# A change to a kernel

A Trainium2 kernel in raw Bass. Each change is traced through the code before it is run; then its result is given, and at the end why.

## The inputs

The reference program's inputs, by name, type and shape:

~~~text
x: float32 [8192, 32]
src: int32 [262144]
dst: int32 [262144]
edge_attr_32: float32 [262144, 32]
edge_attr_4: float32 [262144, 4]
edge_type_64: int32 [262144]
edge_weight: float32 [262144]
L0_gnn_weight: float32 [64, 32, 32]
L3_gnn_W1: float32 [32, 64]
L3_gnn_b1: float32 [64]
L3_gnn_W2: float32 [64, 256]
L3_gnn_b2: float32 [256]
L3_gnn_si_w0: float32 [8, 8]
L3_gnn_si_w1: float32 [8, 8]
~~~

## The kernel

This version passes the check below. Parts that the changes do not touch are left out, as marked.

~~~python
from contextlib import ExitStack
import concourse.bass as bass
from concourse import mybir
P = 128
F = 32
TILES = 16
CHUNK = TILES * P
SLOTS = 4
GROUP = 4
MUL = 8
HALF = 1024
SLOT = 64
LANES = 4
SAMPLE = 4
STEP = 32
# ... lines 16 to 22 stand in the diff
ACT = mybir.ActivationFunctionType
F32 = mybir.dt.float32
# ... lines 25 to 27 left out
AX = mybir.AxisListType
# ... lines 29 to 32 left out
WN = 4 * MUL * MUL
# ... lines 34 to 44 left out
def build(nc, x, src, dst, edge_attr_32, edge_attr_4, edge_type_64, edge_weight, L0_gnn_weight,
          L3_gnn_W1, L3_gnn_b1, L3_gnn_W2, L3_gnn_b2, L3_gnn_si_w0, L3_gnn_si_w1, out):
    NODES = x.shape[0]
    EDGES = src.shape[0]
    RELS = L0_gnn_weight.shape[0]
    BLOCKS = NODES // P
    CHUNKS = EDGES // CHUNK
    COLS = CHUNKS * TILES
    ROUNDS = CHUNKS // SLOTS
    KT = COLS // P
    HIS = NODES // P
# ... lines 56 to 60 left out
    with ExitStack() as ctx:
        def sb(name, shape, dt=F32):
            return ctx.enter_context(nc.sbuf_tensor(name, shape, dt))
        def sem(name):
            return ctx.enter_context(nc.semaphore(name))
# ... lines 66 to 78 left out
        key_i = sb("key_i", [P, COLS], I32)
# ... lines 80 to 100 left out
        ident = sb("ident", [P, P])
# ... lines 102 to 108 left out
        idx = sb("idx", [P, SLOTS, TILES], I32)
# ... lines 110 to 126 left out
        found_row = sb("found_row", [1, P + 2])
        found_col = sb("found_col", [P, 1])
# ... lines 129 to 141 left out
        csr = cut((BLOCKS + 2) * SLOT * 2).bitcast(I32).rearrange("p (b k w) -> p b k w", k=SLOT, w=2)
        stage_w = [cut(HIS * STRIP_D).rearrange("p (h d) -> p h d", d=STRIP_D) for _ in range(2)]
        stage_c = [cut(HIS * STRIP_D // 2).bitcast(F16).rearrange("p (h d) -> p h d", d=STRIP_D) for _ in range(2)]
        half_cols = HALF_D * (P + 4 * HIS) // 2
        half_at = [table_out[:, :, :].rearrange("p a b -> p (a b)")[:, 0:half_cols], cut(half_cols)]
        assert taken[0] == ARENA - 2 * TILES * P
        def half_part(h, at, width):
# ... lines 149 to 156 stand in the diff
        step_lo = [a[:, 0:STEP * P // 2].bitcast(BF16).rearrange("p (g c j) -> p g c j", g=STEP // LANES, j=LANES)
                   for a in step_at]
        step_hi = [a[:, STEP * P // 2:].bitcast(BF16).rearrange("p (g c j) -> p g c j", g=STEP // LANES, j=LANES)
# ... lines 160 to 163 left out
        taken[0] = (BLOCKS + 2) * SLOT * 2
# ... lines 165 to 207 left out
        psum = ctx.enter_context(nc.psum_tensor("psum", [P, 8, 512], F32))
# ... lines 209 to 212 left out
        bank_slot = psum[:, 6, :]
# ... lines 214 to 237 left out
        slot_freed = sem("slot_freed")
# ... lines 239 to 242 left out
        idx_in = [sem(f"idx_in_{s}") for s in range(SLOTS)]
# ... lines 244 to 250 left out
        first_ready = sem("first_ready")
        packed = sem("packed")
# ... lines 253 to 264 stand in the diff
        c_stored = [sem("c_stored_0"), sem("c_stored_1")]
        found_ready = sem("found_ready")
        found_turned = sem("found_turned")
# ... lines 268 to 293 left out
        q_ready = sem("q_ready")
        half_a = sem("half_a")
        half_v = sem("half_v")
        folds = sem("folds")
        msg_ready = sem("msg_ready")
# ... lines 299 to 308 left out
        def numbers_at(eng, ap, least, most):
            return nc.values_load_multi_w_load_instructions(
                ap, [eng.engine], min_val=least, max_val=most,
                skip_runtime_bounds_check_because="worked out on the chip within these bounds")[1]
        def blocks_of(eng, c):
            return numbers_at(eng, meta[0:1, bass.ds(c, 1), :].rearrange("a c k -> a (c k)"), 0, BLOCKS)
        def is_dense(eng):
            return numbers_at(eng, dense_ok[0:1, 0:1], 0, 1)[0]
# ... lines 317 to 322 stand in the diff
            by_lane = lambda a: a.rearrange("(p e) -> p e", p=P)
            sp.dma_start(x_lin, x.rearrange("(p b) f -> p b f", p=P)).then_inc(x_lin_in, 16)
            sp.dma_start(dst_c, by_lane(dst)).then_inc(dst_c_in, 16)
            sp.dma_start(src_c, by_lane(src)).then_inc(edges_c, 16)
            sp.dma_start(w_c, by_lane(edge_weight.bitcast(I32))).then_inc(edges_c, 16)
            sp.dma_start(cols3_of(dst_i), edge_cols(dst)).then_inc(loaded, 16)
            sp.dma_start(cols3_of(src_i), edge_cols(src)).then_inc(loaded, 16)
            sp.dma_start(cols3(key_i), edge_cols(edge_type_64)).then_inc(loaded, 16)
            sp.dma_start(xn[:, :, :], node_rows(x)).then_inc(x_loaded, 16)
            sp.wait_ge(packed, 3)
            sp.dma_start(records[0:EDGES, :].rearrange("(p e) w -> p e w", p=P), rec).then_inc(records_out, 16)
            sp.dma_start(records[EDGES:, :], pad[:, :].bitcast(I32)).then_inc(records_out, 16)
            sp.wait_ge(zeroed, 1)
            for q in range(4):
                sp.dma_start(w1[F * q:F * q + F, 0:HID], L3_gnn_W1).then_inc(w3_loaded, 16)
                sp.dma_start(w_self[F * q:F * q + MUL, 0:MUL], L3_gnn_si_w0).then_inc(w3_loaded, 16)
                for m in range(3):
                    sp.dma_start(w_self[F * q + MUL + m:F * q + F:3, MUL + m:F:3], L3_gnn_si_w1, allow_slow_non_contiguous=True
                                 ).then_inc(w3_loaded, 16)
            sp.dma_start(bias1[0:HID, :], L3_gnn_b1.rearrange("(h a) -> h a", a=1)).then_inc(w3_loaded, 16)
            sp.dma_start(w2_raw[0:HID, :], L3_gnn_W2).then_inc(w3_loaded, 16)
# ... lines 344 to 359 stand in the diff
                                         ).then_inc(edges_in[s], 16)
                            sp.dma_start(sh[:, s, :, :].rearrange("p j f -> p (j f)"),
# ... lines 362 to 368 stand in the diff
                for k in range(2):
                    sp.wait_ge(stored[k], 16 * (CHUNKS // 2))
            def load_strips(l):
                matrix, his = ((adj, SUPER), (counts, 2 * SUPER))[l - 1]
                parts = HIS // his
                for n in range(SUPERS * parts):
                    strip, part_hi = n // parts, n % parts
                    if n >= LOADS:
                        sp.wait_ge(strip_used[l - 1], n - LOADS + 1)
                    elif l == 2:
                        sp.wait_ge(strip_used[0], SUPERS * SUPER - LOADS + n + 1)
# ... lines 380 to 389 left out
            with sp.Else():
                strips_stored(w_stored)
                strips_stored(c_stored)
                sp.dma_start(cols3_of(weight), edge_cols(edge_weight)).then_inc(weight_in, 16)
# ... lines 394 to 397 left out
        def _(pool):
# ... lines 399 to 402 left out
            pool.iota(dst_of[:, :], [[P, BLOCKS + 2]], base=0, channel_multiplier=1).then_inc(iota_done, 1)
            pool.wait_ge(first_ready, 1)
            pool.wait_ge(records_out, 32)
            for b in range(BLOCKS):
                pool.indirect_dma_start(
                    csr[:, b, :, :].rearrange("p k w -> p (k w)"), None, records,
                    bass.IndirectOffsetOnAxis(ap=first_at[:, b:b + 1], axis=0)).then_inc(csr_in, 16)
            for k in range(2):
                pool.wait_ge(table_stored[k], 16 * (BLOCKS // TABLE_GROUP))
            due = [pool.alloc_register(f"idx_due_{s}") for s in range(SLOTS)]
            for s in range(SLOTS):
                pool.reg_mov(due[s], 16)
# ... lines 415 to 422 stand in the diff
                            pool.indirect_dma_start(
                                gathered[:, s, j, :], None, rows[l],
                                bass.IndirectOffsetOnAxis(ap=idx[:, s, j:j + 1], axis=0),
# ... lines 426 to 434 left out
        def _(act):
# ... lines 436 to 440 left out
            for k in range(4):
                act.wait_ge(x_turned, k + 1)
                act.copy(table_xT[:, 512 * k:512 * k + 512], psum[:, 4 + k, :]).then_inc(xT_ready, 1)
# ... lines 444 to 468 left out
            def onehots(l, c, s):
                act.wait_ge(windows_done[l], c + 1)
                for j in range(TILES):
                    a = act.activation(onehot[:, s % 2, j, :], iota1[:, :], ACT.Square, scale=-1.0,
                                       bias=key_all[:, bass.ds(c * TILES + j, 1)])
# ... lines 474 to 479 left out
            act.reg_mov(squares, 1)
            def strip_rows(c, s, due, stored):
# ... lines 482 to 507 stand in the diff
            dense = is_dense(act)
            def strip_sums(l, parts):
                for n in range(SUPERS):
# ... lines 511 to 514 left out
                    for q in range(2):
                        a = act.copy(
                            strip_sum[0:lanes].rearrange("p (q a s d) -> p q a s d", q=2, a=2, s=SLOTS)[:, q],
# ... lines 518 to 524 stand in the diff
                strip_sums(1, HIS // SUPER)
            with act.Else():
# ... lines 527 to 529 left out
            with act.If(dense):
                strip_sums(2, HIS // (2 * SUPER))
# ... lines 532 to 538 stand in the diff
                act.wait_ge(x_turned, g + 5)
                act.wait_ge(self_made, g + 1)
                act.copy(group_xT[:, :], bank_t[:, 0:P]).then_inc(xT_ready, 1)
            def hidden_units(c, s):
                act.wait_ge(edges_turned, c + 1)
                act.wait_ge(hidden_made, c * GROUP + 1)
                act.copy(edge_T[:, :], bank_t).then_inc(edge_T_ready, 1)
# ... lines 546 to 562 left out
                    scale_rows(c + 1, (s + 1) % SLOTS, it if s + 1 < SLOTS else it + 1)
                onehots(3, c, s)
# ... lines 565 to 571 stand in the diff
                beside(CHUNKS - SLOTS + s, s, ROUNDS - 1, following=s + 1 < SLOTS)
            normalise(3)
            act.wait_ge(rows_out[3], 16)
        @block.tensor
        def _(pe):
# ... lines 577 to 584 left out
            def table_group(g):
                for n in range(4):
                    for h in range(2):
# ... lines 588 to 590 left out
                        for q in (2 * h, 2 * h + 1):
                            mm = pe.matmul(psum[:, q, :], table_xT[F * q:F * q + F, P * g:P * g + P],
                                           rel_w[F * q:F * q + F, 512 * n:512 * n + 512],
                                           start=True, stop=True, tile_position=(F * q, 0))
                        mm.then_inc(table_mm, 1)
# ... lines 596 to 599 left out
            def turn_ranges():
                pe.wait_ge(setup, SETUP_MINMAX)
                pe.transpose(psum[:, 5, 0:P], dst_min[:, :], ident[:, :]).then_inc(turned, 1)
                pe.transpose(psum[:, 6, 0:P], dst_max[:, :], ident[:, :]).then_inc(turned, 1)
                pe.wait_ge(setup, SETUP_COL)
                pe.transpose(psum[0:1, 5, 0:P], col_min[:, 0:1], ident[:, :]).then_inc(turned, 1)
                pe.transpose(psum[0:1, 6, 0:P], col_min[:, 1:2], ident[:, :]).then_inc(turned, 1)
                pe.wait_ge(setup, SETUP_ROW)
                pe.matmul(psum[:, 5, 0:P], ones[:, :], row_min[0:1, 0, :], start=True, stop=True).then_inc(turned, 1)
            def count_step(m):
                pe.wait_ge(step_ready, m + 1)
                for u in range(STEP):
                    mm = pe.matmul(psum[:, 7, 0:HIS], step_lo[m % 2][:, u // LANES, :, u % LANES],
                                   step_hi[m % 2][:, u // LANES, :, u % LANES],
                                   start=(m == 0 and u == 0), stop=(m == STEPS - 1 and u == STEP - 1))
                mm.then_inc(step_used, 1)
            def sum_before():
                pe.wait_ge(hist, 1)
                pe.matmul(psum[0:HIS, 4, 0:1], sums[:, :], one_col[:, :], start=True, stop=True).then_inc(prefix, 1)
# ... lines 619 to 633 left out
            def scatter(l, s, tiles):
                for j in tiles:
                    message = msg[:, s % 2, j, :] if l == 3 else gathered[:, s, j, :]
                    mm = pe.matmul(bank_s[:, 0:message.shape[-1]], onehot[:, s % 2, j, :], message,
                                   start=(j == 0), stop=(j == TILES - 1))
                return mm
            extras = pe.alloc_register("pe_extras")
            pe.reg_mov(extras, 0)
# ... lines 642 to 648 stand in the diff
                        scatter(l, s, range(TILES)).then_inc(extra["scattered"], 1)
                        pe.wait_ge(extra["added"], n + 1)
                        pe.reg_add(extras, extras, 1)
            def scatter_chunk(l, c, s, rows_due):
                pe.wait_ge(rows_in[l][s], rows_due)
                if l == 1:
                    pe.wait_ge(weighted, c + 1)
                pe.wait_ge(onehot_ready[l], c + 1)
# ... lines 657 to 720 stand in the diff
            def dense_strips(l, his):
                parts = HIS // his
                lanes = P if l == 1 else 3 * F
                banks = 2 * l - 2
                def turn_strip(n):
# ... lines 726 to 728 left out
                    for q in range(4):
                        mm = pe.matmul(psum[:, 4 + banks + n % 2, F * q:F * q + F], strip_sum[0:lanes, P * q:P * q + P],
                                       stack[0:lanes, :], start=True, stop=True)
                    mm.then_inc(strip_turned[l - 1], 1)
                for n in range(SUPERS):
                    if n >= 2:
                        pe.wait_ge(strip_out[l - 1], n - 1)
                    for m in range(parts):
# ... lines 737 to 741 left out
                        for k in range(his):
                            hi = his * m + k
                            if l == 1:
                                g = hi % 4
                                mm = pe.matmul(psum[F * g:F * g + F, banks + n % 2, :].rearrange("p (s d) -> p s d", d=STRIP_D),
                                               xn[:, hi, :], by_hi[:, k, :, :], start=(hi < 4), stop=(hi >= HIS - 4),
                                               tile_position=(0, F * g))
                            else:
                                mm = pe.matmul(psum[0:lanes, banks + n % 2, :].rearrange("p (s d) -> p s d", d=STRIP_D),
                                               x_parts[:, hi, :, :].rearrange("p k f -> p (k f)"), by_hi[:, k, :, :],
                                               start=(hi == 0), stop=(hi == HIS - 1))
                        mm.then_inc(strip_used[l - 1], 1)
# ... lines 754 to 766 left out
                dense_strips(2, 2 * SUPER)
# ... lines 768 to 774 stand in the diff
                pe.wait_ge(xT_ready, g + 5)
                pe.wait_ge(self_added, g + 1)
                for q in range(4):
                    mm = pe.matmul(psum[:, q, 0:F], group_xT[F * q:F * q + F, :], w_self[F * q:F * q + F, :],
                                   start=True, stop=True, tile_position=(F * q, 0))
                mm.then_inc(self_made, 1)
            pe.wait_ge(self_added, BLOCKS // 4 + 1)
# ... lines 782 to 789 left out
            def hidden_units(c):
                pe.wait_ge(edge_T_ready, c + 2)
                for q in range(GROUP):
                    pe.wait_ge(hidden_ready, c * GROUP + (q + 1))
                    pe.matmul(bank_h[q % 2][0:HID + 1, :], w1[F * q:F * q + F, :], edge_T[F * q:F * q + F, :],
                              start=True, stop=True, tile_position=(F * q, 0)).then_inc(hidden_made, 1)
            def edge_weights(c, s, g):
# ... lines 797 to 799 left out
                for q in range(GROUP):
                    mm = pe.matmul(pair[g % 2][:, WN * q:WN * q + WN], hidden[:, s % 2, q, P * g:P * g + P], w2[:, :],
                                   start=True, stop=True)
                mm.then_inc(w_made, 1)
            def chunk3(c, s, it, prev=True, following=True):
                if following:
                    turn_edges(c + 1, (s + 1) % SLOTS, it if s + 1 < SLOTS else it + 1)
                for g in range(GROUP):
# ... lines 808 to 810 left out
                    if prev and g >= 1:
                        if g == 1:
                            pe.wait_ge(onehot_ready[3], c)
                            pe.wait_ge(msg_ready, c * GROUP + 1)
                            pe.wait_ge(added[3], c)
                        mm = scatter(3, (s - 1) % SLOTS, (range(5), range(5, 11), range(11, TILES))[g - 1])
                if prev:
                    mm.then_inc(scattered[3], 1)
                    scatter_extra(3, c - 1, (s - 1) % SLOTS)
            turn_edges(0, 0, 0)
# ... lines 821 to 827 stand in the diff
                chunk3(CHUNKS - SLOTS + s, s, ROUNDS - 1, following=s + 1 < SLOTS)
            pe.wait_ge(onehot_ready[3], CHUNKS)
            pe.wait_ge(msg_ready, CHUNKS * GROUP + 1)
            pe.wait_ge(added[3], CHUNKS)
            scatter(3, SLOTS - 1, range(TILES)).then_inc(scattered[3], 1)
            scatter_extra(3, CHUNKS - 1, SLOTS - 1)
        @block.vector
        def _(dve):
            chain = [0]
            def link(ins):
                chain[0] += 1
                ins.then_inc(setup, 1)
                dve.wait_ge(setup, chain[0])
# ... lines 841 to 844 left out
            dve.memset(bias1[:, :], 1.0)
# ... lines 846 to 852 stand in the diff
            link(dve.tensor_copy(iota1[:, :], iota_i[:, :]))
            link(dve.tensor_copy(part[:, :], part_i[:, :]))
            link(dve.tensor_scalar(part1[:, :], part[:, :], 1.0, None, ALU.add))
            dve.tensor_scalar(ident[:, :], iota1[:, :], part1[:, 0:1], None, ALU.is_equal).then_inc(ident_done, 1)
            made = [0]
            def pack_link(ins):
                made[0] += 1
                ins.then_inc(csr_setup, 1)
                dve.wait_ge(csr_setup, made[0])
# ... lines 862 to 895 left out
            dve.scalar_tensor_tensor(key_i[:, :], src_i, float(RELS), key_i[:, :], ALU.mult,
                                     ALU.add).then_inc(keys_ready, 1)
# ... lines 898 to 944 left out
            def normalise(l):
# ... lines 946 to 961 left out
                dve.tensor_reduce(st1[:, :], sq[:, :, :], AX.X, ALU.add).then_inc(std_done, 1)
# ... lines 963 to 966 left out
            dve.wait_ge(table_mm, 2 * BLOCKS)
            link(dve.memset(acc[:, :, :], 0.0))
            def slots_made(ins, due):
                ins.then_inc(slots, 1)
                dve.wait_ge(slots, due)
# ... lines 972 to 985 left out
            def take_slots(turn, due):
                dve.wait_ge(slots_turned, turn)
                w_slot = bank_slot[:, 2 * P:3 * P]
                slots_made(dve.tensor_copy(slot_T[:, 0, :], bank_slot[:, 0:P]), due(1))
                slots_made(dve.tensor_copy(slot_T[:, 1, :], bank_slot[:, P:2 * P]), due(2))
                slots_made(dve.tensor_copy(slot_T[:, 2, :], w_slot), due(3))
                slots_made(dve.tensor_tensor(slot_w[:, 0, :], w_slot, slot_T[:, 2, :], ALU.subtract), due(4))
                slots_made(dve.tensor_copy(slot_T[:, 3, :], slot_w[:, 0, :]), due(5))
                slots_made(dve.tensor_tensor(slot_w[:, 1, :], slot_w[:, 0, :], slot_T[:, 3, :], ALU.subtract), due(6))
                slots_made(dve.tensor_copy(slot_T[:, 4, :], slot_w[:, 1, :]), due(7))
            def half_strip(s, h, due, made):
                wide = lambda k, n: slot_T[:, k, 32 * s + HALF_D * h:32 * s + HALF_D * h + HALF_D].rearrange(
# ... lines 998 to 1004 stand in the diff
                                  ALU.is_equal).then_inc(half_ready, 1)
                dve.tensor_tensor(oh_hi[h], over(iota_hi, HIS), wide(1, HIS), ALU.is_equal).then_inc(hi_made, 1)
                dve.wait_ge(hi_made, made)
                for x in range(3):
                    last = dve.tensor_tensor(oh_w[h][x], oh_hi[h], wide(2 + x, HIS), ALU.mult)
                last.then_inc(half_ready, 1)
# ... lines 1011 to 1018 left out
            def add_window(l, b0, c, before, fold, folded_sem, done):
                if l == 3:
# ... lines 1021 to 1025 left out
                    dve.wait_ge(fold, before + 1)
                    dve.tensor_tensor(folded[:, MUL:F], folded_q[:, :], bank_s[:, MA:MQ], ALU.add
                                      ).then_inc(folded_sem, 1)
                    dve.wait_ge(folded_sem, before + 1)
# ... lines 1030 to 1034 left out
            def add_chunk(l, c, s):
                first_block, second_block, end_block = blocks_of(dve, c)
# ... lines 1037 to 1039 left out
                with dve.If(second_block < end_block):
                    cols = bass.ds(c * TILES, TILES)
                    dve.wait_ge(added[l], c + 2)
# ... lines 1043 to 1049 stand in the diff
                        dve.tensor_scalar(window[:, :], window[:, :], float(P), None, ALU.add
                                          ).then_inc(extra["moved"], 1)
# ... lines 1052 to 1055 left out
                        dve.tensor_scalar(mod1[:, :], mod_out[:, :], 1.0, None, ALU.add).then_inc(extra["mod1"], 1)
# ... lines 1057 to 1073 left out
                        if l < 3:
                            dve.sem_inc(extra["fold"], 1)
                            dve.sem_inc(extra["folded"], 1)
                        dve.wait_ge(extra["added"], n + 1)
                        dve.reg_add(extras, extras, 1)
                if l < 3:
                    dve.sem_inc(slot_freed, 1)
                dve.sem_inc(windows_done[l], 1)
            def scatter_layer(l):
                def weigh(c, s, rows_due):
                    dve.wait_ge(rows_in[l][s], rows_due)
# ... lines 1085 to 1127 stand in the diff
            def take_strips(l):
                for n in range(SUPERS):
                    dve.wait_ge(strip_turned[l - 1], n + 1)
                    dve.tensor_copy(acc[:, 4 * n:4 * n + 4, :].rearrange("p b f -> p (b f)"),
                                    psum[:, 2 + 2 * l + n % 2, 0:P]).then_inc(strip_added[l - 1], 1)
                dve.wait_ge(strip_added[l - 1], SUPERS)
                dve.sem_inc(slot_freed, CHUNKS)
# ... lines 1135 to 1143 left out
            with dve.If(dense):
                dve.wait_ge(x_ready, 2)
                link(dve.tensor_copy(x_parts[:, :, 0, :], xn[:, :, :]))
                link(dve.tensor_tensor(rest, xn[:, :, :], x_parts[:, :, 0, :], ALU.subtract))
                link(dve.tensor_copy(x_parts[:, :, 1, :], rest))
                link(dve.tensor_tensor(rest, rest, x_parts[:, :, 1, :], ALU.subtract))
                dve.tensor_copy(x_parts[:, :, 2, :], rest).then_inc(parts_ready, 1)
                take_strips(2)
            with dve.Else():
                scatter_layer(2)
# ... lines 1154 to 1160 stand in the diff
            def messages(c, s, it):
                dve.wait_ge(rows_in[3][s], it * (16 * TILES) + 16 * TILES)
# ... lines 1163 to 1169 left out
                dve.tensor_reduce(zs[:, :, 0:MUL], cprod[:, :, :, :], AX.X, ALU.add).then_inc(c_ready, 1)
                dve.wait_ge(c_ready, c + 1)
                dve.wait_ge(z_scaled, c + 1)
                for g in range(GROUP):
# ... lines 1174 to 1179 left out
                    dve.wait_ge(q_ready, group + 1)
                    dve.tensor_tensor(prod_q[:, :, :, :], split(w[:, :, A_END:Q_END], MUL),
                                      over_o(gathered[:, s, tiles, 0:MUL], MUL), ALU.mult).then_inc(pq_ready, 1)
                    dve.wait_ge(half_a, group + 1)
                    dve.tensor_tensor(prod_a[:, :, :, :], split(w[:, :, 0:A_END], 2 * MUL),
                                      over_o(zs[:, tiles, 0:2 * MUL], 2 * MUL), ALU.mult).then_inc(a_ready, 1)
                    dve.wait_ge(half_v, group + 1)
# ... lines 1187 to 1193 left out
                    dve.wait_ge(msg_ready, group + 1)
                    dve.tensor_reduce(q_sum[:, :, :], prod_q[:, :, :, :], AX.X, ALU.add).then_inc(q_ready, 1)
                    dve.wait_ge(a_ready, group + 1)
                    dve.tensor_tensor(split(to[:, :, 0:MA], MUL), prod_a[:, :, :, 0:MUL], prod_a[:, :, :, MUL:],
                                      ALU.add).then_inc(half_a, 1)
                    dve.wait_ge(pair_free, group + 3)
                    half = prod_v[:, :, :, :, :].rearrange("p j m o i -> p j (m o) i")
                    dve.tensor_tensor(split(to[:, :, MQ:MSG], 4), half[:, :, :, 0:4], half[:, :, :, 4:8], ALU.add
                                      ).then_inc(half_v, 1)
                    dve.wait_ge(q_ready, group + 2)
                    dve.tensor_tensor(split(to[:, :, MA:MQ], 3),
                                      q_sum[:, :, :].unsqueeze(3).to_broadcast([P, GROUP, MUL, 3]),
                                      sh1[:, tiles].unsqueeze(2).to_broadcast([P, GROUP, MUL, 3]), ALU.mult
                                      ).then_inc(msg_ready, 1)
            def release(c):
                dve.wait_ge(msg_ready, c * GROUP + (GROUP + 1))
                dve.sem_inc(z_free, 1)
                dve.sem_inc(slot_freed, 1)
            messages(0, 0, 0)
            release(0)
            for s in range(1, SLOTS):
# ... lines 1215 to 1221 stand in the diff
                    release(it * SLOTS + s)
            add_chunk(3, CHUNKS - 1, SLOTS - 1)
            dve.wait_ge(added[3], CHUNKS + 1)
# ... lines 1225 to 1241 left out
~~~

## The check

Each version is built for the chip and then run in the instruction-level simulator with its race detector on. The run must end, and the outputs must be finite and agree with the reference within bounds. A version can fail by a data race, a semaphore race, a deadlock, NaN or inf, wrong values, a read of memory that it has not written, or a refusal by the build. The simulator fills memory that was never written with NaN and refuses most reads of bytes that still belong to an earlier tile.

## Change 1, to the kernel above

~~~diff
--- before.py
+++ after.py
@@ -16,7 +16,8 @@
 BITS = 13
 STRIP_D = 64
 HALF_D = 16
-GROUP_D = 8
+GROUP_D = 4
+GROUPS = 8
 SUPER = 8
 LOADS = 6
 ALU = mybir.AluOpType
@@ -149,8 +150,10 @@
             a = half_at[h][:, at * HALF_D // 2:(at + width) * HALF_D // 2].bitcast(BF16)
             return a.rearrange("p (g c j) -> p g c j", g=HALF_D // LANES, j=LANES)
         oh_lo = [half_at[h][:, 0:HALF_D * P // 2].bitcast(BF16).rearrange("p (d c) -> p d c", c=P) for h in range(2)]
-        oh_hi = [half_part(h, P, HIS) for h in range(2)]
-        oh_w = [[half_part(h, P + HIS * (x + 1), HIS) for x in range(3)] for h in range(2)]
+        oh_both = [half_part(h, P, 2 * HIS) for h in range(2)]
+        oh_hi = [a[:, :, HIS:2 * HIS, :] for a in oh_both]
+        oh_w = [[oh_both[h][:, :, 0:HIS, :], half_part(h, P + 2 * HIS, HIS), half_part(h, P + 3 * HIS, HIS)]
+                for h in range(2)]
         taken[0] = 0
         step_cols = STEP * (P + HIS) // 2
         step_at = [cut(step_cols) for _ in range(2)]
@@ -253,12 +256,12 @@
         records_out = sem("records_out")
         csr_in = sem("csr_in")
         slots = sem("slots")
+        turn_due = sem("turn_due")
         slots_turned = sem("slots_turned")
         slot_sums = sem("slot_sums")
         half_ready = sem("half_ready")
         hi_made = sem("hi_made")
-        w_strip = sem("w_strip")
-        c_strip = sem("c_strip")
+        strip_made = sem("strip_made")
         w_out = sem("w_out")
         c_out = sem("c_out")
         w_stored = [sem("w_stored_0"), sem("w_stored_1")]
@@ -317,6 +320,8 @@
         SLOT_LINKS, TAKE_LINKS = 8, 7
         def load_slot(l, n):
             return (n + (0 if l == 1 else SUPERS * SUPER)) % LOADS
+        def looped(eng, first, end):
+            return nc.Fori(first, end, engines=bass.OrderedEngineSet([eng.engine]), hint_back_edge=True)
         block = ctx.enter_context(nc.Block())
         @block.sync
         def _(sp):
@@ -344,16 +349,12 @@
             sp.dma_start(w2_raw[HID:HID + 1, :], L3_gnn_b2.rearrange("(a n) -> a n", a=1)).then_inc(w3_loaded, 16)
             src_cols = edge_cols(src)
             def stage(l):
-                with sp.Fori(0, ROUNDS) as it:
+                with looped(sp, 0, ROUNDS) as it:
                     for s in range(SLOTS):
                         c = it * SLOTS + s
                         sp.wait_ge(slot_freed, it * SLOTS + (l * CHUNKS + s + 1))
-                        if l == 0:
-                            sp.dma_start(idx[:, s, :], key_i[:, bass.ds(it * (SLOTS * TILES) + s * TILES, TILES)]
-                                         ).then_inc(idx_in[s], 16)
-                        else:
-                            sp.dma_start(idx[:, s, :], src_cols[:, bass.ds(c, 1), :].rearrange("p c j -> p (c j)")
-                                         ).then_inc(idx_in[s], 16)
+                        sp.dma_start(idx[:, s, :], src_cols[:, bass.ds(c, 1), :].rearrange("p c j -> p (c j)")
+                                     ).then_inc(idx_in[s], 16)
                         if l == 3:
                             sp.dma_start(edge_in[:, s, :, :].rearrange("p j f -> p (j f)"),
                                          edge_rows[bass.ds(c, 1), :, :].rearrange("c p k -> p (c k)")
@@ -362,7 +363,10 @@
                                          sh_rows[bass.ds(c, 1), :, :].rearrange("c p k -> p (c k)")
                                          ).then_inc(edges_in[s], 16)
             sp.wait_ge(keys_ready, 1)
-            stage(0)
+            with looped(sp, 0, CHUNKS // 2) as it:
+                for s in range(2):
+                    sp.wait_ge(slot_freed, it * 2 + (s + SLOTS - 1))
+                    sp.dma_start(idx[:, s, :], key_i[:, bass.ds(it * (2 * TILES) + s * TILES, TILES)]).then_inc(idx_in[s], 16)
             sp.wait_ge(dense_known, 1)
             dense = is_dense(sp)
             def strips_stored(stored):
@@ -415,8 +419,9 @@
             def gather(l):
                 if l >= 1:
                     pool.wait_ge(rows_out[l - 1], 16)
-                with pool.Fori(0, ROUNDS) as it:
-                    for s in range(SLOTS):
+                slots_used = 2 if l == 0 else SLOTS
+                with looped(pool, 0, CHUNKS // slots_used) as it:
+                    for s in range(slots_used):
                         pool.wait_ge(idx_in[s], pool.snap(due[s]))
                         pool.reg_add(due[s], due[s], 16)
                         for j in range(TILES):
@@ -482,26 +487,25 @@
                 if stored is not None:
                     act.wait_ge(w_stored[s % 2], stored)
                     act.wait_ge(c_stored[s % 2], stored)
-                for n in range(4):
+                for n in range(GROUPS):
                     at = GROUP_D * n
                     w_to = stage_w[s % 2].rearrange("p h (a d) -> p a h d", a=2)[:, :, :, at:at + GROUP_D]
                     c_to = stage_c[s % 2].rearrange("p h (a d) -> p a h d", a=2)[:, :, :, at:at + GROUP_D]
-                    made = lambda bank: psum[:, bank:bank + 2, :].rearrange("p a (d h) -> p a h d", h=HIS)
-                    act.wait_ge(w_strip, due(n + 1))
-                    act.copy(w_to, made(2 * (n % 2))).then_inc(w_out, 1)
-                    act.wait_ge(c_strip, due(n + 1))
-                    act.copy(c_to, made(4)).then_inc(c_out, 1)
-                act.wait_ge(w_out, due(4 + 2))
+                    made = psum[:, 2 * (n % 2):2 * (n % 2) + 2, :].rearrange("p a (d k h) -> p k a h d", k=2, h=HIS)
+                    act.wait_ge(strip_made, due(n + 1))
+                    act.copy(w_to, made[:, 0]).then_inc(w_out, 1)
+                    act.copy(c_to, made[:, 1]).then_inc(c_out, 1)
+                act.wait_ge(w_out, due(GROUPS + 2))
                 act.dma_start(adj[bass.ds(c, 1)].rearrange("a p h d -> p (a h) d"), stage_w[s % 2]).then_inc(w_stored[s % 2], 16)
-                act.wait_ge(c_out, due(4 + 1))
+                act.wait_ge(c_out, due(GROUPS + 2))
                 act.dma_start(counts[bass.ds(c, 1)].rearrange("a p h d -> p (a h) d"), stage_c[s % 2]).then_inc(c_stored[s % 2], 16)
             for k in range(2):
                 act.wait_ge(table_stored[k], 16 * (BLOCKS // TABLE_GROUP))
             for s in range(SLOTS):
-                strip_rows(s, s, lambda n: 4 * s + n, 16 * (s // 2) if s >= 2 else None)
-            with act.Fori(1, ROUNDS) as it:
+                strip_rows(s, s, lambda n: GROUPS * s + n, 16 * (s // 2) if s >= 2 else None)
+            with looped(act, 1, ROUNDS) as it:
                 for s in range(SLOTS):
-                    strip_rows(it * SLOTS + s, s, lambda n: it * (4 * SLOTS) + (4 * s + n),
+                    strip_rows(it * SLOTS + s, s, lambda n: it * (GROUPS * SLOTS) + (GROUPS * s + n),
                                it * (8 * SLOTS) + 16 * (s // 2))
             normalise(0)
             act.wait_ge(dense_known, 1)
@@ -518,7 +522,7 @@
                             psum[0:lanes, 2 * l - 2 + n % 2, :].rearrange("p (q s a d) -> p q a s d", q=2, a=2, s=SLOTS)[:, q])
                     a.then_inc(strip_out[l - 1], 1)
             def gathered_onehots(l):
-                with act.Fori(0, ROUNDS) as it:
+                with looped(act, 0, ROUNDS) as it:
                     for s in range(SLOTS):
                         onehots(l, it * SLOTS + s, s)
             with act.If(dense):
@@ -532,7 +536,7 @@
             with act.Else():
                 gathered_onehots(2)
             normalise(2)
-            with act.Fori(0, BLOCKS // 4) as g:
+            with looped(act, 0, BLOCKS // 4) as g:
                 act.wait_ge(x_turned, g + 4)
                 act.copy(group_x[:, :], xn[:, bass.ds(g * 4, 4), :].rearrange("p b f -> p (b f)")
                          ).then_inc(x_staged, 1)
@@ -565,7 +569,7 @@
             act.wait_ge(w3_ready, 1)
             hidden_units(0, 0)
             scale_rows(0, 0, 0)
-            with act.Fori(0, ROUNDS - 1) as it:
+            with looped(act, 0, ROUNDS - 1) as it:
                 for s in range(SLOTS):
                     beside(it * SLOTS + s, s, it)
             for s in range(SLOTS):
@@ -642,7 +646,7 @@
             def scatter_extra(l, c, s):
                 _, second_block, end_block = blocks_of(pe, c)
                 with pe.If(second_block < end_block):
-                    with pe.Fori(second_block, end_block):
+                    with looped(pe, second_block, end_block):
                         n = pe.snap(extras)
                         pe.wait_ge(extra["onehot"], n + 1)
                         pe.wait_ge(added[l], c + 2)
@@ -657,64 +661,50 @@
                 pe.wait_ge(added[l], c + 1)
                 scatter(l, s, range(TILES)).then_inc(scattered[l], 1)
             def turn_slots(due):
-                pe.wait_ge(slots, due)
+                pe.wait_ge(turn_due, due)
                 for k in range(3):
                     t = pe.transpose(bank_slot[:, P * k:P * k + P],
                                      slot_f[:, k, :, :].rearrange("p a k -> p (a k)"), ident[:, :])
                 t.then_inc(slots_turned, 1)
-            def strip_half(s, h, due):
-                pe.wait_ge(half_ready, due(2 * h + 2))
-                for n in range(2 * h, 2 * h + 2):
+            def strip_half(h, due, ready):
+                pe.wait_ge(half_ready, ready(2 * h + 2))
+                for n in range(4 * h, 4 * h + 4):
                     r = n % 2
                     pe.wait_ge(w_out, due(n + 1))
+                    pe.wait_ge(c_out, due(n + 1))
                     for i in range(GROUP_D):
-                        u = GROUP_D * r + i
+                        u = GROUP_D * (n - 4 * h) + i
                         g, j = u // LANES, u % LANES
                         for x in range(3):
                             for a in range(2):
                                 rows_of = slice(SLOT * a, SLOT * a + SLOT)
-                                mm = pe.matmul(psum[:, 2 * r + a, HIS * i:HIS * i + HIS], oh_lo[h][rows_of, u, :],
-                                               oh_w[h][x][rows_of, g, :, j], start=(i == 0 and x == 0),
-                                               stop=(i == GROUP_D - 1 and x == 2), tile_position=(SLOT * a, 0),
-                                               skip_group_check=True)
-                    mm.then_inc(w_strip, 1)
-                    pe.wait_ge(c_out, due(n + 1))
-                    for i in range(GROUP_D):
-                        u = GROUP_D * r + i
-                        g, j = u // LANES, u % LANES
-                        for a in range(2):
-                            rows_of = slice(SLOT * a, SLOT * a + SLOT)
-                            mm = pe.matmul(psum[:, 4 + a, HIS * i:HIS * i + HIS], oh_lo[h][rows_of, u, :],
-                                           oh_hi[h][rows_of, g, :, j], start=(i == 0), stop=(i == GROUP_D - 1),
-                                           tile_position=(SLOT * a, 0), skip_group_check=True)
-                    mm.then_inc(c_strip, 1)
-            turn_slots(SLOT_LINKS)
-            for s in range(SLOTS):
-                due = lambda n: 4 * s + n
-                if s > 0:
-                    scatter_chunk(0, s - 1, s - 1, 16 * TILES)
-                strip_half(s, 0, due)
-                if s > 0:
-                    scatter_extra(0, s - 1, s - 1)
-                strip_half(s, 1, due)
-                if s == 1:
-                    turn_slots(SLOT_LINKS * 2 + TAKE_LINKS)
-            with pe.Fori(1, ROUNDS) as it:
-                for s in range(SLOTS):
-                    due = lambda n: it * (4 * SLOTS) + (4 * s + n)
-                    scatter_chunk(0, it * SLOTS + (s - 1), (s - 1) % SLOTS,
-                                  it * (16 * TILES) + 16 * TILES if s > 0 else it * (16 * TILES))
-                    strip_half(s, 0, due)
-                    scatter_extra(0, it * SLOTS + (s - 1), (s - 1) % SLOTS)
-                    strip_half(s, 1, due)
-                    if s == 1:
-                        turn_slots(it * (SLOT_LINKS + TAKE_LINKS) + (SLOT_LINKS * 2 + TAKE_LINKS))
-            scatter_chunk(0, CHUNKS - 1, SLOTS - 1, 16 * TILES * ROUNDS)
-            scatter_extra(0, CHUNKS - 1, SLOTS - 1)
+                                both = oh_both[h] if x == 0 else oh_w[h][x]
+                                mm = pe.matmul(psum[:, 2 * r + a, 2 * HIS * i:2 * HIS * i + both.shape[2]],
+                                               oh_lo[h][rows_of, u, :], both[rows_of, g, :, j],
+                                               start=(i == 0 and x == 0), stop=(i == GROUP_D - 1 and x == 2),
+                                               tile_position=(SLOT * a, 0), skip_group_check=True)
+                    mm.then_inc(strip_made, 1)
+            def strip_chunk(c, s, due, ready, rows_due):
+                if rows_due is not None:
+                    scatter_chunk(0, c - 1, 1 - s, rows_due)
+                strip_half(0, due, ready)
+                if rows_due is not None:
+                    scatter_extra(0, c - 1, 1 - s)
+                strip_half(1, due, ready)
+            turn_slots(1)
+            for c in range(2):
+                strip_chunk(c, c, lambda n: GROUPS * c + n, lambda n: 4 * c + n, 16 * TILES if c > 0 else None)
+            with looped(pe, 1, CHUNKS // 2) as it:
+                turn_slots(it + 1)
+                for s in range(2):
+                    strip_chunk(it * 2 + s, s, lambda n: it * (2 * GROUPS) + (GROUPS * s + n),
+                                lambda n: it * 8 + (4 * s + n), it * (16 * TILES) + 16 * TILES * s)
+            scatter_chunk(0, CHUNKS - 1, 1, 16 * TILES * (CHUNKS // 2))
+            scatter_extra(0, CHUNKS - 1, 1)
             pe.wait_ge(found_ready, 1)
-            pe.transpose(psum[0:1, 0, 0:P], found_col[:, :], ident[:, :]).then_inc(found_turned, 1)
+            pe.transpose(bank_slot[0:1, 0:P], found_col[:, :], ident[:, :]).then_inc(found_turned, 1)
             def scatter_layer(l):
-                with pe.Fori(0, ROUNDS) as it:
+                with looped(pe, 0, ROUNDS) as it:
                     for s in range(SLOTS):
                         scatter_chunk(l, it * SLOTS + s, s, it * (16 * TILES) + 16 * TILES)
                         scatter_extra(l, it * SLOTS + s, s)
@@ -768,7 +758,7 @@
             with pe.Else():
                 scatter_layer(2)
             pe.wait_ge(w3_ready, 1)
-            with pe.Fori(0, BLOCKS // 4) as g:
+            with looped(pe, 0, BLOCKS // 4) as g:
                 pe.wait_ge(x_staged, g + 1)
                 pe.wait_ge(xT_ready, g + 4)
                 pe.transpose(bank_t[:, 0:P], group_x[:, :], ident[:, :]).then_inc(x_turned, 1)
@@ -821,7 +811,7 @@
             hidden_units(0)
             for s in range(SLOTS):
                 chunk3(s, s, 0, prev=s > 0)
-            with pe.Fori(1, ROUNDS - 1) as it:
+            with looped(pe, 1, ROUNDS - 1) as it:
                 for s in range(SLOTS):
                     chunk3(it * SLOTS + s, s, it)
             for s in range(SLOTS):
@@ -846,7 +836,7 @@
             dve.memset(w_self[:, :], 0.0).then_inc(zeroed, 1)
             for start, n in ((slot_freed, SLOTS), (z_free, 2), (pair_free, 2), (hidden_ready, 2), (hidden_made, 1),
                              (edge_T_ready, 1), (self_made, 1), (self_added, 1), (w_made, 2 * GROUP),
-                             (msg_ready, 1), (q_ready, 1), (half_a, 1), (half_v, 1), (w_out, 2), (c_out, 1),
+                             (msg_ready, 1), (q_ready, 1), (half_a, 1), (half_v, 1), (w_out, 2), (c_out, 2),
                              *((a, 1) for a in added), *((w, 2) for w in windows_done)):
                 dve.sem_inc(start, n)
             dve.wait_ge(iota_done, 4)
@@ -998,7 +988,7 @@
                     "p (g j) -> p g j", j=LANES).unsqueeze(2).to_broadcast([P, HALF_D // LANES, n, LANES])
                 over = lambda a, n: a.unsqueeze(1).to_broadcast([P, HALF_D // LANES, n, LANES])
                 if due is not None:
-                    dve.wait_ge(c_strip, due)
+                    dve.wait_ge(strip_made, due)
                 first_d = 32 * s + HALF_D * h
                 dve.tensor_tensor(oh_lo[h], iota_c[:, :].unsqueeze(1).to_broadcast([P, HALF_D, P]),
                                   slot_T[:, 0, first_d:first_d + HALF_D].unsqueeze(2).to_broadcast([P, HALF_D, P]),
@@ -1043,7 +1033,7 @@
                     dve.tensor_copy(window[:, :], base[:, bass.ds(c, 1)]).then_inc(extra["window"], 1)
                     dve.reg_add(extra_chunks, extra_chunks, 1)
                     nth = dve.snap(extra_chunks)
-                    with dve.Fori(second_block, end_block) as b0:
+                    with looped(dve, second_block, end_block) as b0:
                         n = dve.snap(extras)
                         dve.wait_ge(extra["window"], nth)
                         dve.tensor_copy(mod_i[:, :], dst_f[:, cols]).then_inc(extra["whole"], 1)
@@ -1085,43 +1075,49 @@
                     dve.tensor_tensor(gathered[:, s, :, :], gathered[:, s, :, :],
                                       weight[:, bass.ds(c * TILES, TILES)].unsqueeze(2).to_broadcast([P, TILES, F]),
                                       ALU.mult).then_inc(weighted, 1)
-                with dve.Fori(0, ROUNDS) as it:
+                with looped(dve, 0, ROUNDS) as it:
                     for s in range(SLOTS):
                         if l == 1:
                             weigh(it * SLOTS + s, s, it * (16 * TILES) + 16 * TILES)
                         add_chunk(l, it * SLOTS + s, s)
                 dve.wait_ge(added[l], CHUNKS + 1)
             def strip_chunk(c, s, due, made, before=True):
-                half_strip(s, 0, due(-2) if before else None, made(1))
+                half_strip(s, 0, due(-4) if before else None, made(1))
                 if before:
-                    add_chunk(0, c - 1, (s - 1) % SLOTS)
+                    add_chunk(0, c - 1, (s - 1) % 2)
                 chunk_onehot(c, s)
                 half_strip(s, 1, due(0) if before else None, made(2))
             dve.wait_ge(csr_in, 16 * BLOCKS)
             prepare_slots(0, lambda n: n)
+            dve.sem_inc(turn_due, 1)
             take_slots(1, lambda n: SLOT_LINKS + n)
             for k in range(2):
                 dve.wait_ge(table_stored[k], 16 * (BLOCKS // TABLE_GROUP))
             dve.wait_ge(records_out, 32)
             for s in range(SLOTS):
-                strip_chunk(s, s, lambda n: 4 * s + n, lambda n: 2 * s + n, before=s > 0)
+                strip_chunk(s, s, lambda n: GROUPS * s + n, lambda n: 2 * s + n, before=s > 0)
                 if s == 1:
                     prepare_slots(1, lambda n: SLOT_LINKS + TAKE_LINKS + n)
+                    dve.sem_inc(turn_due, 1)
             take_slots(2, lambda n: SLOT_LINKS * 2 + TAKE_LINKS + n)
-            with dve.Fori(1, ROUNDS) as it:
+            dve.sem_inc(turn_due, 1)
+            with looped(dve, 1, ROUNDS) as it:
                 slot_due = lambda n: it * (SLOT_LINKS + TAKE_LINKS) + (SLOT_LINKS + TAKE_LINKS + n)
                 for s in range(SLOTS):
-                    strip_chunk(it * SLOTS + s, s, lambda n: it * (4 * SLOTS) + (4 * s + n),
+                    strip_chunk(it * SLOTS + s, s, lambda n: it * (GROUPS * SLOTS) + (GROUPS * s + n),
                                 lambda n: it * (2 * SLOTS) + (2 * s + n))
                     if s == 1:
+                        dve.wait_ge(slots_turned, it * 2 + 1)
                         prepare_slots(it + 1, slot_due)
-                take_slots(it + 2, lambda n: slot_due(SLOT_LINKS + n))
-            add_chunk(0, CHUNKS - 1, SLOTS - 1)
+                        dve.sem_inc(turn_due, 1)
+                take_slots(it * 2 + 2, lambda n: slot_due(SLOT_LINKS + n))
+                dve.sem_inc(turn_due, 1)
+            add_chunk(0, CHUNKS - 1, 1)
             dve.wait_ge(added[0], CHUNKS + 1)
-            dve.wait_ge(c_strip, 4 * CHUNKS)
+            dve.wait_ge(strip_made, GROUPS * CHUNKS)
             dve.tensor_reduce(found_col[:, :], found[:, 0:ROUNDS], AX.X, ALU.add).then_inc(found_ready, 1)
             dve.wait_ge(found_turned, 1)
-            link(dve.tensor_reduce(found_row[:, 0:1], psum[0:1, 0, 0:P], AX.X, ALU.add))
+            link(dve.tensor_reduce(found_row[:, 0:1], bank_slot[0:1, 0:P], AX.X, ALU.add))
             link(dve.tensor_scalar(found_row[:, 1:2], found_row[:, 0:1], float(EDGES), None, ALU.is_equal))
             dve.tensor_copy(dense_ok[:, :], found_row[:, 1:2]).then_inc(dense_known, 1)
             normalise(0)
@@ -1154,7 +1150,7 @@
                 dve.sem_inc(setup, 4)
             normalise(2)
             link(dve.memset(acc[:, BLOCKS:, :], 0.0))
-            with dve.Fori(0, BLOCKS // 4) as g:
+            with looped(dve, 0, BLOCKS // 4) as g:
                 dve.wait_ge(self_made, g + 2)
                 dve.tensor_scalar(acc[:, bass.ds(g * 4, 4), :], psum[:, 0:4, 0:F], SI_SCALE / ALPHA, None,
                                   ALU.mult).then_inc(self_added, 1)
@@ -1215,7 +1211,7 @@
                 messages(s, s, 0)
                 add_chunk(3, s - 1, s - 1)
                 release(s)
-            with dve.Fori(1, ROUNDS) as it:
+            with looped(dve, 1, ROUNDS) as it:
                 for s in range(SLOTS):
                     messages(it * SLOTS + s, s, it)
                     add_chunk(3, it * SLOTS + (s - 1), (s - 1) % SLOTS)
~~~

### Trace

1. Hunks, in order.
 - GROUP_D goes 8 to 4 and GROUPS = 8 is new.
 - `oh_both` lays `oh_w[h][0]` and `oh_hi` side by side.
 - `w_strip` and `c_strip` become `strip_made`; `turn_due` is new.
 - `looped` replaces the per-engine `Fori` everywhere.
 - sync: stage(0) becomes a two-slot loop.
 - pool: `gather(0)` uses two slots.
 - act: `strip_rows` runs 8 groups from banks 0-3.
 - tensor: one matmul yields weights and counts; turns run per pair of chunks; `found_turned` moves to `bank_slot` (bank 6).
 - vector: `c_out` starts at 2; new thresholds, `turn_due` increments, and a wait on `slots_turned`.

2. Sizes. The old `made` split 512 columns into d=8, so HIS = 64 and BLOCKS = 64. The new `(d k h)` with k=2, h=64 gives d = 512/128 = 4 = GROUP_D. Eight groups of 4 fill the 32 d of each a; `at` ends at 28+4. Shapes agree: `made[:, 0]` is p a h d, and so is `w_to`.

3. Half buffers. `oh_both` is columns P to P+2·HIS, and the other two parts end at P+4·HIS, which is `half_cols`' bound. So no growth. `oh_hi` is the upper half, `oh_w[h][0]` the lower. Both are strided views [P,4,64,4] with matching three free dims, legal for the vector engine. Do the writes precede the reads? `oh_hi` increments `hi_made`, which is waited on, then three multiplies run and the last increments `half_ready`. The tensor engine waits `ready(2*h+2)` before any read, and that count includes the multiplies.

4. Matmul columns. For x=0 the output is 128i to 128i+128 (i=3 ends at 512, one bank); for x=1,2 it is 128i to 128i+64, the weight half (k=0). Does the sum come out right under the written bits? `start` is set only at i=0, x=0 and clears the bank's bits. For i=0, x=0 overwrites 0..127 and x=1,2 add on 0..63. For i=1, x=0 meets clear bits at 128..255 and overwrites, then x=1,2 add. Counts at k=1 get one write. The Trainium skill's PSUM page gives that rule: a matmul without the first flag overwrites where the bit is clear. Row tiles a=0 and a=1 write banks 2r and 2r+1, so two row tiles never share a bank. `u = GROUP_D*(n-4h)+i` runs 0..15 in each half, equal to HALF_D.

5. Bank reuse. Group G = 8c+n waits `w_out` and `c_out` at G+1. Both start at 2, so G-1 copies of each kind must be complete, i.e. through group G-2, the previous user of the same pair of banks. G=0 and 1 pass at once; G=2 needs 3, one copy; group 9 (c=1, n=1) needs 10, eight copies. `c_out` starting at 1 would have stalled, but the diff sets `(c_out, 2)`. The tensor loop's `it*16 + 8s + n` and act's `it*32 + 8s + n` are both 8c+n. Act waits `due(GROUPS + 2)` on each before the DMA, which is all eight copies.

6. Half-buffer overwrite. Half 0 of chunk c waits `strip_made` at 8c-4: groups 0-3 of chunk c-1 are done. Half 1 waits 8c: groups 4-7 are done. At c=1 these are 4 and 8. `half_ready` is 4 per chunk; the tensor side's `it*8 + 4s + n` is 4c+n. The dropped `c_strip` wait is covered, because the same matmul sequence makes both.

7. Two slots in layer 0. The load of chunk c waits `slot_freed` at c+3. It starts at 4, so c=0 and 1 go, c=2 needs 5 (chunk 0 freed), and the last needs CHUNKS+2, freed by chunk CHUNKS-3, the slot's previous user. Rows due: s=0 reads slot 1 at `it*256`, s=1 reads slot 0 at `it*256+256`; the last is 256·CHUNKS/2. The one-hot index 1-s is the parity of c-1. Vector passes `(s - 1) % 2`.

8. Could stage(1) reload slot 0 early? It waits only CHUNKS+1, while chunk CHUNKS-2 frees slot 0 at CHUNKS+3. The gap is real by counts, but `sp.wait_ge(dense_known, 1)` stands between, and `dense_known` follows `added[0]` at CHUNKS+1 and the found chain, by which time all layer 0 scatters are over. The `due` registers carry over per slot: idx_in[2] and [3] still expect 16, which matches no earlier increments.

9. Turns. Vector increments `turn_due`: 1 after prepare(0), 2 after prepare(1) past chunk 1, 3 after take 2, then two a round. Tensor: turn 1 at the start, turn `it+1` before chunk 2·it. Turn 2 precedes chunk 2, turn 3 chunk 4, turn 4 chunk 6. Take 2 after chunk 3 needs turned 2: it is reached. Round 1 waits turned 3 before prepare(2), sets 4, and takes at 4. The last tensor turn needs 2·ROUNDS; vector reaches 2·ROUNDS+1. Last take waits 2·ROUNDS, the number of turns.

10. Could this lock? Turn 2 waits for vector to finish chunk 1's halves and prepare. Those need chunk 0's groups and scatter 0, which tensor issues in its chunk 1, before turn 2. Turn 3 waits for vector's chunk 3, whose halves need chunk 2's groups and `add_chunk(2)`; scatter 2 is issued in tensor's chunk 3, before turn 3. No cycle.

11. Is the extra odd turn harmful? It rereads `slot_f` and rewrites bank 6. `turn_due` 3 follows `take_slots(2)`, whose every bank 6 read is followed by a wait in `slots_made`. `slot_f` is rewritten only after `dve.wait_ge(slots_turned, it * 2 + 1)`. Turn 4 waits for that prepare. Whether prepare's eighth link also waits before `sem_inc` is in lines left out.

12. The found transpose. Tensor writes bank 6 after `found_ready`, which follows the last take on vector; vector reads it after `found_turned`. The result is [1,128] on partition 0, as before. Later dense strips reuse banks 0 and 1; their operand loads follow `strips_stored`, which follow act's copies.

13. `looped`: each former `X.Fori` keeps its bounds and engine, including the run-time `second_block, end_block`. The builder's signature for `Fori` with `engines` is not visible; no fault is shown.

14. Forecast. Every traced count and bank agrees with its counterpart. The riskiest new access is the dummy turn's read of `slot_f` and write of bank 6, closed by the wait on `slots_turned` and by `turn_due` after the take. What remains open is the left-out tail of `prepare_slots` and the loop builder's arguments; the version should pass.

Verdict before the run: it passes the check (chance of passing: 77 in 100).

### Result

The version passed the check. It also gave the right result on a Trainium2 chip.

## Why change 1 passed

A near version failed with a data race:

~~~text
PsumBankConflict: PSUM bank conflict (core 0): PE WRITE(psum) and the earlier Activation READ(psum) both use PSUM bank 0, partitions 0-31, and nothing orders them: the earlier instruction is Activation instruction #2468 and engine PE is only synchronized with Activation instructions through #2466.
Prior Instruction I-2364 : ACT TensorCopy out=[dt.float16@arena_set+37400:[[55808, 128], [32, 2], [64, 64], [1, 4]]] in=[dt.float32@psum_set+64:[[4096, 128], [512, 2], [1, 64], [128, 4]]]  update:S[c_out]++1
[cut]
~~~

From that version to this one:

~~~diff
--- before.py
+++ after.py
@@ -703,5 +703,5 @@
             scatter_extra(0, CHUNKS - 1, 1)
             pe.wait_ge(found_ready, 1)
-            pe.transpose(psum[0:1, 0, 0:P], found_col[:, :], ident[:, :]).then_inc(found_turned, 1)
+            pe.transpose(bank_slot[0:1, 0:P], found_col[:, :], ident[:, :]).then_inc(found_turned, 1)
             def scatter_layer(l):
                 with looped(pe, 0, ROUNDS) as it:
@@ -1118,5 +1118,5 @@
             dve.tensor_reduce(found_col[:, :], found[:, 0:ROUNDS], AX.X, ALU.add).then_inc(found_ready, 1)
             dve.wait_ge(found_turned, 1)
-            link(dve.tensor_reduce(found_row[:, 0:1], psum[0:1, 0, 0:P], AX.X, ALU.add))
+            link(dve.tensor_reduce(found_row[:, 0:1], bank_slot[0:1, 0:P], AX.X, ALU.add))
             link(dve.tensor_scalar(found_row[:, 1:2], found_row[:, 0:1], float(EDGES), None, ALU.is_equal))
             dve.tensor_copy(dense_ok[:, :], found_row[:, 1:2]).then_inc(dense_known, 1)
~~~

The place most easily broken is the found transpose. In layer 0, `act.copy(w_to, made[:, 0])` and `act.copy(c_to, made[:, 1])` read banks 0-3, so the last user of banks 0 and 1 is group 8·CHUNKS-2. The tensor engine's last gates, for group 8·CHUNKS-1, need 8·CHUNKS on `w_out` and `c_out`. Both start at 2, so they prove copies only through group 8·CHUNKS-3. `found_ready` adds nothing: vector gets there through `strip_made` and `added[0]`, not through Activation's copies.

The near version wrote `psum[0:1, 0, 0:P]` there, and the message names that pair: a PE write against an Activation read of bank 0 with `update:S[c_out]++1`. The passing version writes `bank_slot[0:1, 0:P]`, bank 6, which in `turn_slots` and `take_slots` the tensor engine writes and vector reads, and which Activation's strip copies do not touch. Vector's last take ends before `found_ready`, and vector reads the result after `found_turned`.

In the earlier kernel bank 0 was safe. `c_out` started at 1, so the last group waited for the count copy of the group before it, and Activation issued that group's weight copy first on its FIFO queue. The rule is the PSUM page's: two engines on one bank and quadrant need an ordering; the message reports the same.

The trace in hindsight. The forecast was right. Step 12 decided it: the transpose goes to bank 6 after `found_ready`, which follows the last take. It did not ask why the transpose left bank 0, where step 5's own count, copies proven only through group G-2, leaves the last even group's copies unordered. The risk named in step 14, the extra turn, was a different one, and the printed waits close it. Step 13 is false as worded: not each former `Fori` keeps its bounds, since `pe.Fori(1, ROUNDS)` became `looped(pe, 1, CHUNKS // 2)` and the layer 0 loops of sync and pool now run to `CHUNKS // 2`; the counts of steps 7 and 9 already use the new bounds, so the forecast did not suffer. Step 11 rested on the left-out end of `prepare_slots`, step 12's remark on dense strips on left-out loads, and step 13 on the unseen `Fori` arguments. The pass settles that the builder takes those arguments and that the check finds no fault in the left-out lines.

To carry over. When a change moves a PSUM bank to a new reader or loosens a double-buffer count, recount which copies the last wait proves and check every later write to that bank outside the loop, since a gate that trails by two groups leaves the last two groups' copies unproven.
